# Two-layer cross-attention transformer with dense and routed expert feed-forward stages

A Trainium2 kernel in raw Bass, and a series of changes to it. Each change is traced through the code, then its result is given.

`build_schedule` writes one list of steps, `SCHEDULE`, and each engine's block walks that list in order and runs its own part of each step. The PE fills the PSUM banks `SA`, `SB`, `OB` and the two general banks `X[0]` and `X[1]`; other engines empty them. `X_COUNT` numbers every fill of the two general banks, so `x_full` and `x_read` order each fill behind the read of the fill before it. `SB_FILL` numbers the exp and hidden steps in the same way for `s_sb_used`. GpSimd loads most of the weights and computes small statistics, while SP moves the split keys and queries through DRAM into the stacked buffers `K` and `Q`.

## The inputs

The reference program's inputs, by name, type and shape:

~~~text
x: float32 [2, 256, 128]
ctx_1024: float32 [2, 512, 128]
L0_xattn_Wq: float32 [128, 128]
L0_xattn_bq: float32 [128]
L0_xattn_Wk: float32 [128, 128]
L0_xattn_bk: float32 [128]
L0_xattn_Wv: float32 [128, 128]
L0_xattn_bv: float32 [128]
L0_xattn_Wo: float32 [128, 128]
L0_xattn_bo: float32 [128]
L0_ffn_w_red: float32 [128, 16]
L0_ffn_wg: float32 [8, 16]
L0_ffn_w1: float32 [8, 128, 512]
L0_ffn_b1: float32 [8, 512]
L0_ffn_w2: float32 [8, 512, 128]
L0_ffn_b2: float32 [8, 128]
L1_xattn_wq: float32 [128, 128]
L1_xattn_wk: float32 [64, 128]
L1_xattn_wv: float32 [64, 128]
L1_xattn_wo: float32 [128, 128]
L1_xattn_ln_gamma: float32 [128]
L1_xattn_ln_beta: float32 [128]
L1_ffn_router_W: float32 [128, 15]
L1_ffn_router_b: float32 [15]
L1_ffn_sW1: float32 [128, 128]
L1_ffn_sb1: float32 [128]
L1_ffn_sW2: float32 [128, 128]
L1_ffn_sb2: float32 [128]
L1_ffn_eW1: float32 [15, 128, 128]
L1_ffn_eb1: float32 [15, 128]
L1_ffn_eW2: float32 [15, 128, 128]
L1_ffn_eb2: float32 [15, 128]
~~~

## The kernel

This version passes the check below. Parts that the changes do not touch are left out, as marked.

~~~python
from contextlib import ExitStack
import numpy as np
import concourse.bass as bass
from concourse import mybir
F32 = mybir.dt.float32
BF16 = mybir.dt.bfloat16
U32 = mybir.dt.uint32
ALU = mybir.AluOpType
ACT = mybir.ActivationFunctionType
AX = mybir.AxisListType.X
P = 128
D = 128
B = 2
R = 2
NQ = R * P
NK = 512
KT = NK // P
H = 16
DH = D // H
NG = H // 4
E0, F0, GD = 8, 512, 16
FC = F0 // P
E1 = 15
TOP = 3
QSCALE = float(1.0 / np.sqrt(DH))
LN_EPS = 1e-5
MAGIC = 1.5 * 2.0 ** 23
LOWEST = -3.0e38
MARK = 3.0e38
BLOCKS = 6
K_PART = ((0, 1, 2), (3, 5), (4,))
Q_PART = ((2, 3, 4), (0, 5), (1,))
STACK = 8 * BLOCKS
VW = DH + 1
VPAD = 32 - VW
K_PARTS = ((2, 1), (1, 1))
def value_head(layer, s):
    p, a = divmod(s, 2)
    return s if layer == 0 else 2 * (p // 2) + a
def key_group(layer, p):
    return p if layer == 0 else p // 2
ON_SCALAR = [("att_turn", 0, 0), ("att_turn", 1, 0), ("bias0", 0), ("bias0", 1), ("bias1", 0), ("bias1", 1),
    ("red0", 1), ("turn", "f0", 0), ("turn", "f0", 1), ("turn", "f1", 1), ("turn", "q0", 0), ("turn", "q0", 1),
    ("turn", "q1", 0), ("turn", "q1", 1)]
ON_GPSIMD = [("kproj", 1, 0), ("kproj", 1, 1)]
def build_schedule():
    steps = []
    def scores(u):
        steps.append(("scores", u // 4, u % 4))
        if u % 4 == 3:
            due.append(u // 4)
    def max_rows():
        while due:
            steps.append(("max_rows", due.pop(0)))
    due = []
    def attend(u, ahead=None, values=True):
        max_rows()
        if ahead is not None:
            scores(ahead)
        steps.append(("exp", u // 4, u % 4))
        if values:
            steps.append(("values", u // 4 - 1, u % 4))
    def add(*extra):
        steps.extend(extra)
    def hidden0(b, first, last):
        for n in range(first, last):
            add(("hidden0", b, n // 2, n % 2))
            yield n
    def output0(b, n):
        add(("output0", b, n // 2, n % 2))
    add(("constants",), ("stats", "q0", 0), ("w0_turn", 0), ("ctx_turn", 0), ("norm", "q0", 0), ("turn", "q0", 0),
        ("kproj", 0, 0), ("qproj", 0, 0), ("kstack", 0, 0), ("qstack", 0, 0), ("w0_turn", 1), ("vproj", 0, 0),
        ("ctx_turn", 1), ("stats", "q0", 1), ("norm", "q0", 1), ("ctx_measure",))
    for u in range(4):
        scores(u)
    add(("turn", "q0", 1), ("kproj", 0, 1), ("qproj", 0, 1))
    max_rows()
    for u in range(4, 8):
        scores(u)
    add(("kstack", 0, 1), ("vproj", 0, 1), ("qstack", 0, 1), ("residual",))
    extra = {
        0: [("load_w1", 0)], 1: [("load_w1", 1), ("load_small", 0)], 2: [("load_small", 2), ("load_small", 1)],
        3: [("load_expert", 0)], 5: [("w1_measure",), ("load_expert", 1)], 6: [("ctx_quant",), ("bias_turn",)],
        7: [("w1_quant",), ("load_expert", 2)], 8: [("wg_norm",)], 9: [("w1_turn",), ("load_expert", 3)],
        10: [("ctxq_turn", 0)], 11: [("kproj", 1, 0), ("load_expert", 4)], 12: [("load_small", 3)],
        13: [("ctxq_turn", 1), ("load_expert", 5)], 14: [("vproj", 1, 0)], 15: [("kproj", 1, 1), ("load_expert", 6)],
        16: [("kstack", 1, 0)], 17: [("vproj", 1, 1), ("load_expert", 7)],
        19: [("out_turn", 0, 0)], 20: [("att_turn", 0, 0)], 21: [("out_proj", 0, 0), ("stats", "f0", 0)],
        22: [("norm", "f0", 0), ("kstack", 1, 1)], 23: [("turn", "f0", 0)],
    }
    for u in range(24):
        attend(u, u + 8, u >= 4)
        add(*extra.get(u, []))
    extra = {1: [("red0", 0)], 3: [("logits0", 0)]}
    for n in hidden0(0, 0, 2 * E0):
        add(*extra.get(n, []))
    max_rows()
    add(("gate_exp0", 0))
    for u in range(24, 32):
        attend(u)
        if u % 2:
            output0(0, (u - 25) // 2)
    for kt in range(4):
        add(("values", 7, kt))
        output0(0, 4 + kt)
    output0(0, 8)
    add(("out_turn", 0, 1))
    output0(0, 9)
    add(("bias0", 0))
    output0(0, 10)
    add(("att_turn", 0, 1))
    output0(0, 11)
    add(("out_proj", 0, 1), ("stats", "f0", 1))
    output0(0, 12)
    add(("norm", "f0", 1))
    for n in range(13, 16):
        output0(0, n)
    add(("turn", "f0", 1), ("end0", 0), ("stats", "q1", 0), ("load_routed",))
    extra = {0: [("red0", 1), ("norm", "q1", 0)], 2: [("logits0", 1)], 4: [("quant", "q1", 0)], 5: [("turn", "q1", 0)],
             6: [("qproj", 1, 0)], 7: [("qstack", 1, 0)]}
    for n in hidden0(1, 0, 2 * E0):
        add(*extra.get(n, []))
    add(("gate_exp0", 1))
    for u in range(32, 40):
        scores(u)
        output0(1, u - 32)
        if u == 37:
            max_rows()
        if u == 35:
            add(("bias0", 1))
    extra = {40: [("end0", 1), ("stats", "q1", 1)], 41: [("norm", "q1", 1)], 43: [("quant", "q1", 1)], 44: [("turn", "q1", 1)],
             45: [("qproj", 1, 1)], 46: [("qstack", 1, 1)]}
    for u in range(32, 48):
        attend(u, u + 8 if u + 8 < 48 else None, u >= 36)
        if u < 40:
            output0(1, u - 24)
        add(*extra.get(u, []))
    extra = {48: [("norm", "o1", 0)], 49: [("quant", "o1", 0)], 50: [("att_turn", 1, 0)], 51: [("out_proj", 1, 0)],
             52: [("stats", "f1", 0)], 53: [("norm", "f1", 0)], 54: [("turn", "f1", 0)], 55: [("logits1", 0)], 56: [("pick1", 0)]}
    max_rows()
    for u in range(48, 56):
        scores(u)
        if u < 52:
            add(("values", 11, u - 48))
        if u == 52:
            add(("out_turn", 1, 0), ("stats", "o1", 0))
        if u == 53:
            max_rows()
    done = [-2, 0]
    def routed(b, units):
        for _ in range(units):
            e, half = done[0], done[1]
            if half == 0 and e + 2 <= E1:
                add(("hidden1", b, e + 2))
            if half == 1 and e >= 0:
                add(("output1", b, e))
            done[1] = 1 - half
            if half == 1:
                done[0] = e + 1
    for u in range(48, 64):
        attend(u, u + 8 if u + 8 < 64 else None, u >= 52)
        add(*extra.get(u, []))
        if u >= 56:
            routed(0, 2)
        if u == 60:
            add(("bias1", 0))
    for kt in range(4):
        add(("values", 15, kt))
        routed(0, 2)
    tail = [("out_turn", 1, 1), ("stats", "o1", 1), ("norm", "o1", 1), ("quant", "o1", 1), ("att_turn", 1, 1),
            ("out_proj", 1, 1), ("stats", "f1", 1), ("norm", "f1", 1), ("turn", "f1", 1)]
    while done[0] <= E1:
        if tail:
            add(tail.pop(0))
        routed(0, 2)
    add(*tail)
    add(("store", 0))
    done[:] = [-2, 0]
    routed(1, 2)
    add(("logits1", 1))
    routed(1, 2)
    add(("pick1", 1))
    while done[0] <= E1:
        routed(1, 2)
        if done[0] == 6:
            add(("bias1", 1))
    add(("store", 1))
    return steps
SCHEDULE = build_schedule()
X_FILLS = {
    "ctxq_turn": lambda s: [s[1]], "kproj": lambda s: [0], "vproj": lambda s: [1] if s[1] else [],
    "turn": lambda s: [int(s[1] == "q0")],
    "qproj": lambda s: [1], "bias_turn": lambda s: [0], "w1_measure": lambda s: [1],
    "w1_turn": lambda s: [1], "out_turn": lambda s: [0, 1], "att_turn": lambda s: [0],
    "out_proj": lambda s: [1], "red0": lambda s: [0], "logits0": lambda s: [1],
    "max_rows": lambda s: [0], "bias0": lambda s: [0, 1], "logits1": lambda s: [1], "bias1": lambda s: [0, 1],
    "output0": lambda s: [s[3]], "output1": lambda s: [s[2] % 2],
}
X_COUNT = {}
_seen = [0, 0]
for _s in SCHEDULE:
    for _x in X_FILLS.get(_s[0], lambda s: [])(_s):
        _seen[_x] += 1
        X_COUNT[_x, _s] = _seen[_x]
SB_FILL = {}
for _s in SCHEDULE:
    if _s[0] in ("exp", "hidden0", "hidden1"):
        SB_FILL[_s] = sum(2 if _t[0] == "exp" else 1 for _t in SB_FILL)
def outputs_before(step):
    kind, b = ("output0", "output1")[int(step[0] == "bias1")], step[1]
    return max(s[2] for s in SCHEDULE[:SCHEDULE.index(step)] if s[0] == kind and s[1] == b)
ORDER = {}
for _s in SCHEDULE:
    ORDER.setdefault(_s[0], []).append(_s)
def exp_before(step):
    done = [s for s in SCHEDULE[:SCHEDULE.index(step)] if s[0] == "exp"]
    return done[-1] if done else None
def nth(*step):
    return ORDER[step[0]].index(step) + 1
def transformer(nc, x, ctx, Wq, bq, Wk, bk, Wv, bv, Wo, bo, w_red, wg, w1, b1, w2, b2, wq1, wk1, wv1, wo1,
                gamma, beta, rW, rb, sW1, sb1, sW2, sb2, eW1, eb1, eW2, eb2, out):
    with ExitStack() as stack:
        def sb(name, shape, dt=F32):
            return stack.enter_context(nc.sbuf_tensor(name, shape, dt))
        def sem(name):
            return stack.enter_context(nc.semaphore(name))
        stack.enter_context(nc.allow_low_precision(reason="exact splits into bfloat16 parts; the shift of a softmax cancels"))
        ident = sb("ident", [P, P])
        negident = sb("negident", [P, P], BF16)
        ones = sb("ones", [P, P])
        halves = sb("halves", [P, P])
        expo = sb("expo", [P, 8])
        expo_half = sb("expo_half", [P, 8])
        xin = sb("xin", [P, B, R, D])
        xres = sb("xres", [P, B, R, D])
        bo_b = sb("bo_b", [P, D])
        gamma_b = sb("gamma_b", [P, D])
        beta_b = sb("beta_b", [P, D])
        rb_b = sb("rb_b", [P, E1])
        x1 = xres
        x2 = sb("x2", [P, B, R, D])
        x3 = xin
        hn = sb("hn", [P, B, R, D])
        hT = sb("hT", [P, B, NQ])
        att = sb("att", [P, B, R, D])
        attT = sb("attT", [P, B, NQ])
        acc = sb("acc", [P, B, R, D])
        bst = sb("bst", [P, B, R, 6])
        mv = sb("mv", [P, B, R, 2])
        vareps = sb("vareps", [P, B, R])
        rstd = sb("rstd", [P, B, R])
        sumsq = sb("sumsq", [P, B, R])
        amax = sb("amax", [P, B, R])
        ms = sb("ms", [P, B, R])
        rms = sb("rms", [P, B, R])
        mxn = sb("mxn", [P, B, R])
# ... lines 257 to 279 left out
        K = [sb("K0", [P, B, 8, NK], BF16), sb("K1", [P, B, 4, NK], BF16)]
        Q = [sb("Q", [P, B, 8, NQ], BF16)] * 2
        V = [sb("V0", [P, B, KT, H * VW + VPAD]), sb("V1", [P, B, KT, 8 * VW + VPAD])]
# ... lines 283 to 328 left out
        k_dram = [[nc.dram_tensor(f"k_dram{n}{b}", [BLOCKS, 2, 64 // (n + 1), NK], BF16, kind="Internal").ap() for b in range(B)]
                  for n in range(2)]
        q_dram = [[nc.dram_tensor(f"q_dram{n}{b}", [BLOCKS, 2, 64, NQ], BF16, kind="Internal").ap() for b in range(B)]
                  for n in range(2)]
        SA = [stack.enter_context(nc.psum_tensor(f"SA{n}", [P, 512], F32)) for n in range(3)]
        SB = [stack.enter_context(nc.psum_tensor(f"SB{n}", [P, 512], F32)) for n in range(2)]
        OB = stack.enter_context(nc.psum_tensor("OB", [P, 512], F32))
        X = [stack.enter_context(nc.psum_tensor(f"X{n}", [P, 512], F32)) for n in range(2)]
# ... lines 337 to 366 left out
        def xread(bank, *step):
            return x_read[bank], X_COUNT[bank, step]
        def xfull(bank, *step):
            return x_full[bank], X_COUNT[bank, step]
        def used(*step):
            return s_sb_used, SB_FILL[step] + (2 if step[0] == "exp" else 1)
        def split_group(g):
            return g // 8, g % 8 // NG, g % NG
        def part_buffer(step):
            return (nth(*step) - 1) % 2
        def parts_free(engine, step):
            before = nth(*step) - 2
            if before > 0:
                _, n, b = ORDER[step[0]][before - 1]
                engine.wait_ge((s_kwr if step[0] == "kproj" else s_qwr)[n][b], 16 * 3)
        def read_stack(engine, dst, dram, half, slots, done):
            cols = slice(slots.start * dram.shape[3], slots.stop * dram.shape[3])
            engine.dma_start(dst[64 * half:64 * half + STACK, slots].rearrange("r s c -> r (s c)"),
                             dram[:, half].rearrange("j (d s) c -> j d (s c)", d=DH)[:, :, cols]).then_inc(done, 16)
        def read_keys(engine, n, b, part):
            parts, groups = K_PARTS[n][b], 8 // (n + 1)
            slots = slice(part * groups // parts, (part + 1) * groups // parts)
            for a in range(2):
                read_stack(engine, K[n][:, b, :, :], k_dram[n][b], a, slots, s_kst[n][b][part])
        def read_queries(engine, n, b):
            for a in range(2):
                read_stack(engine, Q[n][:, b, :, :], q_dram[n][b], a, slice(0, 8), s_qst[n][b])
        block = stack.enter_context(nc.Block())
        @block.sync
        def _(sp):
# ... lines 397 to 403 left out
            def write_part(parts, part, blocks, dram, written):
                rows, _, cols = parts.shape
                step = blocks[1] - blocks[0] if len(blocks) > 1 else 1
                src = parts[:, part:part + 1, :].broadcast_to([rows, len(blocks), cols])
                sp.dma_start(dram[blocks[0]:blocks[-1] + 1:step].rearrange("m a r c -> (a r) m c"), src).then_inc(written, 16)
            for step in SCHEDULE:
                kind = step[0]
                if kind == "kproj":
                    _, n, b = step
                    for part in range(3):
                        sp.wait_ge(s_kp, 3 * (nth(*step) - 1) + part + 1)
                        write_part(kp[0:P // (n + 1), part_buffer(step), :, :], part, K_PART[part], k_dram[n][b], s_kwr[n][b])
                elif kind == "qproj":
                    _, n, b = step
                    for part in range(3):
                        sp.wait_ge(s_qp, 3 * (nth(*step) - 1) + part + 1)
                        write_part(qp[:, part_buffer(step), :, :], part, Q_PART[part], q_dram[n][b], s_qwr[n][b])
                elif kind == "kstack":
                    _, n, b = step
                    sp.wait_ge(s_kwr[n][b], 16 * 3)
                    read_keys(sp, n, b, 0)
                elif kind == "qstack":
                    _, n, b = step
                    if step != ("qstack", 0, 0):
                        sp.wait_ge(s_qwr[n][b], 16 * 3)
                        read_queries(sp, n, b)
                    if K_PARTS[n][b] == 2:
                        read_keys(sp, n, b, 1)
                elif kind == "max_rows":
                    n, b, g = split_group(step[1])
                    sp.wait_ge(*xread(0, *step))
                    for a in range(2):
                        row = 64 * a + STACK
                        sp.dma_start(Q[n][row:row + 1, b, 2 * g:2 * g + 2, :],
                                     nm[2 * a:2 * a + 2, step[1] % 4, :]).then_inc(s_shift[step[1] % 4], 16)
                elif kind == "store":
                    b = step[1]
                    sp.wait_ge(*xread(E1 % 2, "output1", b, E1))
                    sp.dma_start(out[b].rearrange("(r p) d -> p r d", p=P), acc[:, b, :, :]).then_inc(s_stored, 16)
            sp.wait_ge(s_stored, 16 * B)
        @block.gpsimd
        def _(pool):
            count = [0]
            def then(ins):
                count[0] += 1
                ins.then_inc(s_p, 1)
                pool.wait_ge(s_p, count[0])
            then(pool.memset(ident[:, :], 0.0))
            pool.affine_select(out=ident[:, :], in_=ident[:, :], compare_op=ALU.not_equal, fill=1.0, base=0,
                               pattern=[[-1, P]], channel_multiplier=1).then_inc(s_ident, 1)
            pool.memset(expo[:, :], -0.5).then_inc(s_vfill, 1)
            pool.memset(expo_half[:, :], 0.5).then_inc(s_vfill, 1)
            pool.memset(one_row[:, :], 1.0).then_inc(s_row, 1)
            for n in range(2):
                pool.memset(V[n][:, :, :, :].rearrange("p b k c -> p (b k c)"), 1.0).then_inc(s_vone, 1)
            pool.wait_ge(s_vfill, 2)
            for step in SCHEDULE:
                kind = step[0]
                if kind in ("load_w1", "load_small", "load_expert") and exp_before(step):
                    pool.wait_ge(*used(*exp_before(step)))
                if kind == "stats":
                    _, stage, b = step
                    pool.wait_ge(s_stats, nth(*step))
                    then(pool.tensor_scalar(vareps[:, b, :], mv[:, b, :, 1], 1.0, LN_EPS, ALU.mult, ALU.add))
                    pool.tensor_tensor(rstd[:, b, :], vareps[:, b, :], expo[:, 0:R], ALU.pow).then_inc(s_rstd, 1)
                elif kind == "norm" and step[1] in ("q1", "o1"):
                    b = step[2]
                    pool.wait_ge(s_sq, NORMQ.index(step) + 1)
                    then(pool.tensor_scalar(ms[:, b, :], sumsq[:, b, :], 1.0 / D, 1e-6, ALU.mult, ALU.add))
                    pool.tensor_tensor(rms[:, b, :], ms[:, b, :], expo[:, 0:R], ALU.pow).then_inc(s_rms, 1)
                elif kind == "kstack" and step[1:] == (0, 0):
                    pool.wait_ge(s_row, 1)
                    for n in range(2):
                        groups = 8 // (n + 1)
                        for a in range(2):
                            row = 64 * a + STACK
                            pool.dma_start(K[n][row:row + 1, :, :, :].rearrange("r b g c -> r (b g) c"),
                                           one_row[:, :].unsqueeze(1).broadcast_to([1, B * groups, NK])).then_inc(s_ones[n], 16)
                    pool.dma_start(bo_b[:, :], bo.rearrange("(o d) -> o d", o=1).broadcast_to([P, D])).then_inc(in_bo, 16)
                elif kind == "residual":
                    pool.wait_ge(in_x[0], 16)
                    pool.wait_ge(in_x[1], 16)
                    pool.wait_ge(in_bo, 16)
                    for b in range(B):
                        for r in range(R):
                            last = pool.tensor_tensor(xres[:, b, r, :], xin[:, b, r, :], bo_b[:, :], ALU.add)
                    last.then_inc(s_xres, 1)
                elif step in ON_GPSIMD:
                    _, n, b = step
                    rows, u = P // (n + 1), part_buffer(step)
                    pool.wait_ge(*xread(0, *step))
                    parts_free(pool, step)
                    pool.tensor_copy(kp[0:rows, u, 0, :], kf[0:rows, :]).then_inc(s_kp, 1)
                    pool.wait_ge(s_kp, 3 * (nth(*step) - 1) + 1)
                    then(pool.tensor_tensor(kr[0:rows, u, :], kf[0:rows, :], kp[0:rows, u, 0, :], ALU.subtract))
                    pool.tensor_copy(kp[0:rows, u, 1, :], kr[0:rows, u, :]).then_inc(s_kp, 1)
                    pool.wait_ge(s_kp, 3 * (nth(*step) - 1) + 2)
                    pool.tensor_tensor(kp[0:rows, u, 2, :], kr[0:rows, u, :], kp[0:rows, u, 1, :], ALU.subtract).then_inc(s_kp, 1)
                elif step == ("load_w1", 0):
                    pool.dma_start(w1n[:, 0, :], wq1).then_inc(in_w1n, 16)
                    pool.dma_start(w1n[0:64, 1, :], wk1).then_inc(in_w1n, 16)
                elif step == ("load_w1", 1):
                    pool.dma_start(w1n[64:128, 1, :], wv1).then_inc(in_w1n, 16)
                    pool.dma_start(w1n[:, 2, :], wo1).then_inc(in_w1n, 16)
                elif step == ("load_small", 0):
                    pool.dma_start(b1r[:, :], b1.rearrange("e (c f) -> (e c) f", c=FC)).then_inc(in_route, 16)
                    pool.dma_start(b2r[:, :], b2).then_inc(in_route, 16)
                    pool.dma_start(wgn[:, :], wg).then_inc(in_route, 16)
                elif step == ("load_small", 1):
                    pool.dma_start(wreds[:, :], w_red).then_inc(in_route, 16)
                    pool.dma_start(e1r[0:E1, :], eb1).then_inc(in_route, 16)
                    pool.dma_start(e1r[E1:E1 + 1, :], sb1.rearrange("(o d) -> o d", o=1)).then_inc(in_route, 16)
                elif step == ("load_small", 2):
                    pool.dma_start(e2r[0:E1, :], eb2).then_inc(in_route, 16)
                    pool.dma_start(e2r[E1:E1 + 1, :], sb2.rearrange("(o d) -> o d", o=1)).then_inc(in_route, 16)
                    pool.dma_start(rWs[:, :], rW).then_inc(in_route, 16)
                elif step == ("load_small", 3):
                    pool.dma_start(gamma_b[:, :], gamma.rearrange("(o d) -> o d", o=1).broadcast_to([P, D])).then_inc(in_gb, 16)
                    pool.dma_start(beta_b[:, :], beta.rearrange("(o d) -> o d", o=1).broadcast_to([P, D])).then_inc(in_gb, 16)
                    pool.dma_start(rb_b[:, :], rb.rearrange("(o d) -> o d", o=1).broadcast_to([P, E1])).then_inc(in_gb, 16)
                elif kind == "load_expert":
                    e = step[1]
                    pool.dma_start(w1s[:, e, :], w1[e]).then_inc(in_f0, 16)
                    pool.dma_start(w2s[:, e, :, :], w2[e].rearrange("(c f) d -> f c d", c=FC)).then_inc(in_f0, 16)
                elif kind == "load_routed":
                    pool.wait_ge(*used("exp", 7, 3))
                    pool.dma_start(e1w[:, 0:E1, :], eW1.rearrange("e d h -> d e h")).then_inc(in_f1, 16)
                    pool.dma_start(e1w[:, E1, :], sW1).then_inc(in_f1, 16)
                    pool.dma_start(e2w[:, 0:E1, :], eW2.rearrange("e h d -> h e d")).then_inc(in_f1, 16)
                    pool.dma_start(e2w[:, E1, :], sW2).then_inc(in_f1, 16)
                elif kind == "ctx_measure":
                    pool.wait_ge(s_csq, 2)
                    then(pool.tensor_scalar(cstat[:, 2, :], cstat[:, 0, :], 1.0 / D, 1e-6, ALU.mult, ALU.add))
# ... lines 537 to 560 left out
        def _(act):
# ... lines 562 to 566 left out
            for step in SCHEDULE:
# ... lines 568 to 572 left out
                elif kind == "ctxq_turn":
                    c = step[1]
                    act.wait_ge(x_full[c], X_COUNT[c, step])
                    act.wait_ge(s_v0_full, 2)
                    act.wait_ge(*xread(0, "kproj", 0, 1))
                    act.activation(ctxT[:, c * NK:(c + 1) * NK], X[c][:, :], ACT.Copy).then_inc(x_read[c], 1)
                elif kind == "kproj" and step in ON_GPSIMD:
# ... lines 580 to 680 left out
                elif kind == "hidden0":
                    _, b, e, q = step
                    if (b, e, q) == (0, 0, 0):
                        act.wait_ge(*xread(0, "bias_turn"))
                    if b and q == 0:
                        act.wait_ge(*xfull(1, "output0", b - 1, e, 1))
# ... lines 687 to 702 left out
        def _(dve):
            count = [0]
            def then(ins):
                count[0] += 1
                ins.then_inc(s_v, 1)
                dve.wait_ge(s_v, count[0])
            for step in SCHEDULE:
                kind = step[0]
                if kind == "w0_turn":
                    dve.wait_ge(s_w0_full, step[1] + 1)
                    if step[1] == 0:
                        dve.tensor_copy(wT[0][:, 0, :].rearrange("i (a d p) -> i a d p", a=2, d=8),
                                        SB[0][:, 0:D].rearrange("i (p a d) -> i a d p", p=8, a=2))
                        dve.tensor_scalar(wT[0][:, 1, :].rearrange("i (a d p) -> i a d p", a=2, d=8),
                                          SB[0][:, D:2 * D].rearrange("i (p a d) -> i a d p", p=8, a=2),
                                          QSCALE, None, ALU.mult).then_inc(s_wT, 1)
                        dve.wait_ge(in_bias0, 32)
                        dve.tensor_scalar(bqs[:, :], bias3[:, 0:1], QSCALE, None, ALU.mult).then_inc(s_bqs, 1)
                    else:
                        dve.tensor_copy(wT[0][:, 2:4, :].rearrange("i n o -> i (n o)"), SB[1][:, 0:2 * D]).then_inc(s_wT, 1)
                elif kind == "constants":
# ... lines 724 to 728 left out
                    dve.wait_ge(s_ident, 1)
                    dve.tensor_scalar(negident[:, :], ident[:, :], -1.0, None, ALU.mult).then_inc(s_ident, 1)
                    for t in (lg0, lg1, rep0, rep1):
                        last = dve.memset(t[:, :, :], LOWEST)
# ... lines 733 to 751 left out
                elif kind == "norm":
                    _, stage, b = step
                    src = stage_in[stage]
                    if stage == "o1":
                        dve.wait_ge(in_gb, 48)
                        dve.wait_ge(s_stats, nth("stats", stage, b))
                        for r in range(R):
                            last = dve.tensor_scalar(hn[:, b, r, :], src[:, b, r, :], mv[:, b, r, 0:1], None, ALU.subtract)
                        then(last)
                    dve.wait_ge(s_rstd, nth("stats", stage, b))
                    if stage == "o1":
                        for r in range(R):
# ... lines 764 to 795 left out
                elif kind == "kproj" and step not in ON_GPSIMD:
                    u, done = part_buffer(step), 3 * (nth(*step) - 1)
                    dve.wait_ge(s_kp, done + 1)
                    dve.scalar_tensor_tensor(kr[:, u, :], X[0][:, :], bias3[:, 1:2], kp[:, u, 0, :],
                                             ALU.add, ALU.subtract).then_inc(x_read[0], 1)
                    dve.wait_ge(*xread(0, *step))
                    dve.tensor_copy(kp[:, u, 1, :], kr[:, u, :]).then_inc(s_kp, 1)
                    dve.wait_ge(s_kp, done + 2)
                    dve.tensor_tensor(kp[:, u, 2, :], kr[:, u, :], kp[:, u, 1, :], ALU.subtract).then_inc(s_kp, 1)
                elif kind == "qproj":
                    u, done = part_buffer(step), 3 * (nth(*step) - 1)
                    dve.wait_ge(s_qp, done + 1)
                    if step[1] == 0:
                        last = dve.scalar_tensor_tensor(qr[:, u, :], X[1][:, 0:NQ], bqs[:, :], qp[:, u, 0, :],
# ... lines 810 to 814 left out
                    dve.tensor_copy(qp[:, u, 1, :], qr[:, u, :]).then_inc(s_qp, 1)
                    dve.wait_ge(s_qp, done + 2)
                    dve.tensor_tensor(qp[:, u, 2, :], qr[:, u, :], qp[:, u, 1, :], ALU.subtract).then_inc(s_qp, 1)
                elif kind == "scores":
# ... lines 819 to 838 left out
                elif kind == "ctx_quant":
# ... lines 840 to 844 left out
                    then(dve.scalar_tensor_tensor(cstat[:, 5, :], cstat[:, 5, :], 127.0, cstat[:, 3, :], ALU.mult, ALU.mult))
                    dve.tensor_scalar(cstat[:, 6, :], cstat[:, 4, :], 1.0 / 127.0, None, ALU.mult).then_inc(s_cstat, 1)
                elif kind == "wg_norm":
                    dve.wait_ge(s_wgnorm, 1)
                    then(dve.tensor_scalar(wgs[:, 1:2], wgs[:, 1:2], 1e-4, None, ALU.max))
                    then(dve.reciprocal(wgs[:, 2:3], wgs[:, 1:2]))
                    dve.tensor_scalar(wgn[:, :], wgn[:, :], wgs[:, 2:3], None, ALU.mult).then_inc(s_wgn, 1)
                elif kind == "w1_measure":
                    dve.wait_ge(in_w1n, 64)
# ... lines 854 to 890 left out
                elif kind == "att_turn" and step not in ON_SCALAR:
                    _, n, b = step
                    dve.wait_ge(x_full[0], X_COUNT[0, step])
                    if n == 0:
                        dve.wait_ge(in_bv, 16)
                        dve.tensor_scalar(attT[:, b, :], X[0][:, 0:NQ], bias3[:, 2:3], None, ALU.add).then_inc(x_read[0], 1)
                    else:
                        dve.tensor_copy(attT[:, b, :], X[0][:, 0:NQ]).then_inc(x_read[0], 1)
# ... lines 899 to 910 left out
                elif kind == "logits0":
# ... lines 912 to 920 left out
                    then(last)
                    dve.tensor_scalar(ntop0[:, b, :], top0[:, :, 0], -1.0, None, ALU.mult).then_inc(s_gate, 1)
                    then(dve.tensor_copy(rep0[:, :, 0:1], top0[:, :, 0:1]))
                    for r in range(R):
# ... lines 925 to 959 left out
                elif kind == "logits1":
# ... lines 961 to 967 left out
                    then(last)
                    dve.tensor_scalar(ntop1[:, :], top1[:, :, 0], -1.0, None, ALU.mult).then_inc(s_gate, 1)
                    then(dve.tensor_copy(rep1[:, :, 0:TOP], top1[:, :, 0:TOP]))
                    for r in range(R):
# ... lines 972 to 1005 left out
        def _(pe):
            pe.wait_ge(s_ident, 1)
            def fill(bank, step):
                n = X_COUNT[bank, step]
                if n > 1:
                    pe.wait_ge(x_read[bank], n - 1)
            for step in SCHEDULE:
# ... lines 1013 to 1051 left out
                elif kind == "turn":
# ... lines 1053 to 1055 left out
                    if stage in ("q0", "f0", "f1"):
                        pe.wait_ge(s_norm, nth("norm", stage, b))
                    else:
                        pe.wait_ge(s_quant, nth("quant", stage, b))
# ... lines 1060 to 1062 left out
                elif kind == "kproj":
# ... lines 1064 to 1068 left out
                    else:
                        pe.wait_ge(*xread(1, "w1_turn"))
                        pe.wait_ge(*xread(b, "ctxq_turn", b))
                    rows = P // (n + 1)
                    pe.matmul(X[0][0:rows, :], wT[n][:, 0, 0:rows], ctxT[:, b * NK:(b + 1) * NK],
                              start=True, stop=True).then_inc(x_full[0], 1)
                elif kind == "vproj":
# ... lines 1076 to 1080 left out
                    else:
                        fill(1, step)
                        pe.wait_ge(*xread(1, "w1_turn"))
                        pe.wait_ge(*xread(b, "ctxq_turn", b))
                        bank, full = X[1], x_full[1]
                    w = D // (n + 1)
# ... lines 1087 to 1090 left out
                elif kind == "qproj":
                    _, n, b = step
                    fill(1, step)
                    pe.wait_ge(*xread(X_FILLS["turn"](("turn", ("q0", "q1")[n]))[0], "turn", ("q0", "q1")[n], b))
                    if n == 0:
                        pe.wait_ge(s_wT, 1)
                    else:
                        pe.wait_ge(*xread(1, "w1_turn"))
                    pe.matmul(X[1][:, 0:NQ], wT[n][:, 1, :], hT[:, b, :], start=True, stop=True).then_inc(x_full[1], 1)
                elif kind == "scores":
# ... lines 1101 to 1148 left out
                elif kind == "values":
                    _, gg, kt = step
                    n, b, g = split_group(gg)
                    if kt == 0:
                        pe.wait_ge(*used("exp", gg, 3))
                        if n == 0:
                            pe.wait_ge(s_v0, b + 1)
                        else:
                            pe.wait_ge(*xread(1, "vproj", n, b))
                        if gg:
                            pe.wait_ge(s_ob_read, gg)
# ... lines 1160 to 1227 left out
                elif kind == "output0":
                    _, b, e, r = step
                    pe.wait_ge(*used("hidden0", b, e, 1))
                    fill(r, step)
                    for c in range(FC):
# ... lines 1233 to 1263 left out
                elif kind == "output1":
                    _, b, e = step
                    pe.wait_ge(*used("hidden1", b, e))
                    fill(e % 2, step)
                    n = b * (E1 + 1) + e
# ... lines 1269 to 1294 left out
_INS = ["x", "ctx_1024", "L0_xattn_Wq", "L0_xattn_bq", "L0_xattn_Wk", "L0_xattn_bk", "L0_xattn_Wv", "L0_xattn_bv",
# ... lines 1296 to 1299 left out
def kernel(**inputs):
# ... lines 1301 to 1304 left out
    for name in _INS:
        a = np.ascontiguousarray(inputs[name])
        arrays[f"in_{name}_dram"] = a
        args.append(nc.dram_tensor(f"in_{name}_dram", a.shape, mybir.dt.from_np(a.dtype), kind="ExternalInput").ap())
    args.append(nc.dram_tensor("out_0_dram", (B, NQ, D), F32, kind="ExternalOutput").ap())
# ... lines 1310 to 1313 left out
~~~

## The check

Each version is built for the chip and then run in the instruction-level simulator with its race detector on. The run must end, and the outputs must be finite and agree with the reference within bounds. A version can fail by a data race (a PSUM bank conflict among them), a semaphore race, a deadlock, NaN or inf, wrong values, a read of memory that it has not written, or a refusal by the build. The simulator fills memory that was never written with NaN and refuses most reads of bytes that still belong to an earlier tile.

## Change 1, to the kernel above

~~~diff
--- before.py
+++ after.py
@@ -80,11 +80,11 @@
     add(("kstack", 0, 1), ("vproj", 0, 1), ("qstack", 0, 1), ("residual",))
     extra = {
         0: [("load_w1", 0)], 1: [("load_w1", 1), ("load_small", 0)], 2: [("load_small", 2), ("load_small", 1)],
-        3: [("load_expert", 0)], 5: [("w1_measure",), ("load_expert", 1)], 6: [("ctx_quant",), ("bias_turn",)],
-        7: [("w1_quant",), ("load_expert", 2)], 8: [("wg_norm",)], 9: [("w1_turn",), ("load_expert", 3)],
-        10: [("ctxq_turn", 0)], 11: [("kproj", 1, 0), ("load_expert", 4)], 12: [("load_small", 3)],
-        13: [("ctxq_turn", 1), ("load_expert", 5)], 14: [("vproj", 1, 0)], 15: [("kproj", 1, 1), ("load_expert", 6)],
-        16: [("kstack", 1, 0)], 17: [("vproj", 1, 1), ("load_expert", 7)],
+        3: [("load_expert", 0)], 4: [("ctx_measure",), ("load_expert", 1)], 5: [("w1_measure",), ("load_expert", 2)],
+        6: [("ctx_quant",), ("bias_turn",), ("load_expert", 3)],
+        7: [("w1_quant",), ("load_expert", 4)], 8: [("wg_norm",), ("load_expert", 5)], 9: [("w1_turn",), ("load_expert", 6)],
+        10: [("ctxq_turn", 0), ("load_expert", 7)], 11: [("kproj", 1, 0)], 12: [("load_small", 3)], 13: [("ctxq_turn", 1)],
+        14: [("vproj", 1, 0)], 15: [("kproj", 1, 1)], 16: [("kstack", 1, 0)], 17: [("vproj", 1, 1)],
         19: [("out_turn", 0, 0)], 20: [("att_turn", 0, 0)], 21: [("out_proj", 0, 0), ("stats", "f0", 0)],
         22: [("norm", "f0", 0), ("kstack", 1, 1)], 23: [("turn", "f0", 0)],
     }
~~~

A `("ctx_measure",)` entry is added after the exp of unit 4, and `load_expert` 1 to 7 are issued at units 4 to 10. Two things are to be checked: whether each wait on `in_f0` and on `used(*exp_before(step))` can be met at the new load positions, and whether `SCHEDULE` holds `ctx_measure` only as often as the counts on `s_csq` and the accesses to `cstat` allow.

Units 4 to 10 carry `load_expert` 1 to 7. An exp of unit u has `SB_FILL` 2u, so `used(*exp_before(step))` asks `s_sb_used` for 2u + 2, from 10 to 22. Each of those exps stands ahead of its load in `SCHEDULE`, and `in_f0` still collects 32 per expert in the same order. These waits can be met.

`SCHEDULE` now holds `("ctx_measure",)` twice, since the opening list keeps its entry. On Pool the step waits for `s_csq` at 2 and then reads `cstat[:, 0, :]`, which another engine fills. When the step comes round again, that engine writes column 0 a second time. `s_csq` runs from writer to reader. The read's own increment goes to `s_p` through `then`, and its value lives in the private `count` of Pool's block, so it gives the writer nothing to wait on. The second write of `cstat` races with Pool's first read.

Pool's second run would also rewrite `cstat[:, 2, :]` behind a threshold already met. Pool must first pass `used` for unit 3 and issue two more DMAs, so the column 0 write can be met first.

Verdict: it fails with a data race.

Result: the version failed with a data race.

~~~text
RaceCondition: Single-core race (core 0)
WRITE(cstat) without proper synchronization with prior op READ(cstat) which is Pool instruction #22, but this WRITE is only synchronized with Pool instructions through #21.
Prior Instruction I-211 :  PL TensorScalarPtr wait:S[s_csq]>=2 out=[dt.float32@cstat_set+16:[[56, 128], [1, 8]]] in=[dt.float32@cstat_set:[[56, 128], [1, 8]], 0.0078125, 0.000001] op0=AluOpType.mult reverse0=False op1=AluOpType.add reverse1=False apply_transpose=False is_tensor_scalar_addr=False is_scalar_tensor_tensor=False is_tensor_tensor_scan=False negate_second_output=False  update:S[s_p]++1
[cut]
~~~

## Change 2, to the kernel above

~~~diff
--- before.py
+++ after.py
@@ -70,7 +70,7 @@
         add(("output0", b, n // 2, n % 2))
     add(("constants",), ("stats", "q0", 0), ("w0_turn", 0), ("ctx_turn", 0), ("norm", "q0", 0), ("turn", "q0", 0),
         ("kproj", 0, 0), ("qproj", 0, 0), ("kstack", 0, 0), ("qstack", 0, 0), ("w0_turn", 1), ("vproj", 0, 0),
-        ("ctx_turn", 1), ("stats", "q0", 1), ("norm", "q0", 1), ("ctx_measure",))
+        ("ctx_turn", 1), ("stats", "q0", 1), ("norm", "q0", 1))
     for u in range(4):
         scores(u)
     add(("turn", "q0", 1), ("kproj", 0, 1), ("qproj", 0, 1))
@@ -80,11 +80,11 @@
     add(("kstack", 0, 1), ("vproj", 0, 1), ("qstack", 0, 1), ("residual",))
     extra = {
         0: [("load_w1", 0)], 1: [("load_w1", 1), ("load_small", 0)], 2: [("load_small", 2), ("load_small", 1)],
-        3: [("load_expert", 0)], 5: [("w1_measure",), ("load_expert", 1)], 6: [("ctx_quant",), ("bias_turn",)],
-        7: [("w1_quant",), ("load_expert", 2)], 8: [("wg_norm",)], 9: [("w1_turn",), ("load_expert", 3)],
-        10: [("ctxq_turn", 0)], 11: [("kproj", 1, 0), ("load_expert", 4)], 12: [("load_small", 3)],
-        13: [("ctxq_turn", 1), ("load_expert", 5)], 14: [("vproj", 1, 0)], 15: [("kproj", 1, 1), ("load_expert", 6)],
-        16: [("kstack", 1, 0)], 17: [("vproj", 1, 1), ("load_expert", 7)],
+        3: [("load_expert", 0)], 4: [("ctx_measure",), ("load_expert", 1)], 5: [("w1_measure",), ("load_expert", 2)],
+        6: [("ctx_quant",), ("bias_turn",), ("load_expert", 3)],
+        7: [("w1_quant",), ("load_expert", 4)], 8: [("wg_norm",), ("load_expert", 5)], 9: [("w1_turn",), ("load_expert", 6)],
+        10: [("ctxq_turn", 0), ("load_expert", 7)], 11: [("kproj", 1, 0)], 12: [("load_small", 3)], 13: [("ctxq_turn", 1)],
+        14: [("vproj", 1, 0)], 15: [("kproj", 1, 1)], 16: [("kstack", 1, 0)], 17: [("vproj", 1, 1)],
         19: [("out_turn", 0, 0)], 20: [("att_turn", 0, 0)], 21: [("out_proj", 0, 0), ("stats", "f0", 0)],
         22: [("norm", "f0", 0), ("kstack", 1, 1)], 23: [("turn", "f0", 0)],
     }
@@ -459,8 +459,6 @@
             pool.wait_ge(s_vfill, 2)
             for step in SCHEDULE:
                 kind = step[0]
-                if kind in ("load_w1", "load_small", "load_expert") and exp_before(step):
-                    pool.wait_ge(*used(*exp_before(step)))
                 if kind == "stats":
                     _, stage, b = step
                     pool.wait_ge(s_stats, nth(*step))
~~~

`ctx_measure` moves to unit 4, `load_expert` 1 to 7 move to units 4 to 10, and the GpSimd wait on `used(*exp_before(step))` before loads goes. Two things are to be checked: whether the buffers the loads write are free, and their completions awaited by readers, without that wait, and whether `ctx_measure` at unit 4 still precedes `ctx_quant` on each engine with its inputs intact.

The deleted line only waits and increments nothing, so no other engine's count moves. Each load has its own destination: `w1s[:, e, :]` and `w2s[:, e, :, :]` are written once per expert, and `w1n` in four separate pieces. No printed step ahead of a load touches these buffers. `load_routed` has its own `pool.wait_ge(*used("exp", 7, 3))`, which stays. Readers wait on the DMAs themselves: `dve.wait_ge(in_w1n, 64)` is four times 16, `dve.wait_ge(in_gb, 48)` is three times 16, and `in_f0` still counts sixteen DMAs of 16 each, issued in the same expert order and at no later unit than before.

`ctx_measure` stands once, after the exp of unit 4, and `ctx_quant` after that of unit 6. Every engine walks `SCHEDULE` in that order. Pool reads `cstat[:, 0, :]` behind `pool.wait_ge(s_csq, 2)`, and the printed uses of `cstat` lie in these two steps alone, so nothing between the old place and the new one disturbs it. `expo` is filled before the loop begins. Neither the measuring step nor a load appears in `X_FILLS` or `SB_FILL`, so every bank count keeps its value.

Verdict: it passes the check.

Result: the version passed the check.

## Change 3, on top of change 2

~~~diff
--- before.py
+++ after.py
@@ -126,7 +126,7 @@
         output0(1, u - 32)
         if u == 37:
             max_rows()
-        if u == 35:
+        if u == 34:
             add(("bias0", 1))
     extra = {40: [("end0", 1), ("stats", "q1", 1)], 41: [("norm", "q1", 1)], 43: [("quant", "q1", 1)], 44: [("turn", "q1", 1)],
              45: [("qproj", 1, 1)], 46: [("qstack", 1, 1)]}
@@ -212,9 +212,6 @@
 ORDER = {}
 for _s in SCHEDULE:
     ORDER.setdefault(_s[0], []).append(_s)
-def exp_before(step):
-    done = [s for s in SCHEDULE[:SCHEDULE.index(step)] if s[0] == "exp"]
-    return done[-1] if done else None
 def nth(*step):
     return ORDER[step[0]].index(step) + 1
 def transformer(nc, x, ctx, Wq, bq, Wk, bk, Wv, bv, Wo, bo, w_red, wg, w1, b1, w2, b2, wq1, wk1, wv1, wo1,
~~~

`("bias0", 1)` is placed one `output0` step earlier in the second batch, and the function `exp_before` is deleted. Two things are to be checked: whether no remaining code calls `exp_before`, and whether the wait that `outputs_before` yields for `("bias0", 1)` names `output0` steps that every engine reaches before it waits on them.

In the printed kernel `exp_before` is called on two lines, both in the GpSimd loop ahead of the loads. The version it starts from has neither line, so deleting the function leaves no printed call behind.

The loop over `range(32, 40)` adds one `output0` per unit, and halves alternate. Ahead of the bias step now stand both halves of expert 0 and only `("output0", 1, 1, 0)` of expert 1. `outputs_before` returns `max(s[2] ...)`, which is 1, and so names an expert whose second half is scheduled one unit later.

On `X[1]` the fills are numbered 26 for `("output0", 1, 0, 1)`, 27 for `("bias0", 1)` and 28 for `("output0", 1, 1, 1)`. The bias step's wait on that expert, in a line left out, covers this half too, so it holds back its read of fill 27 until `x_read[1]` is 28. That value needs fill 28, and the PE's `fill(r, step)` waits for `x_read[1]` at 27 before that matmul. The count stays at 26 and neither side moves. SP goes no further than `("max_rows", 8)`, which needs fill 37 of `X[0]` and lies beyond the stalled matmul.

Verdict: it deadlocks.

Result: the version deadlocked.

~~~text
DeadlockException: Deadlock detected!
simulate(): machine quiescent with 38 timeline(s) still parked — deadlock:
  core 0 I-1453: parked on SemWait { wait: SyncWait { sync_type: semaphore, id: 130, ant_name: Some("x1_read"), wait_mode: sem_ge_imm, wait_value: Some(28), wait_reg: None }, receive_overhead_ns: 7 }
  core 0 I-1455: parked on DeviceAcquire { device: Engine { engine: DVE, component: WAIT_STAGE }, role: OTHER, parts: DeviceParts { mask: 65535, mode: 0 } }
  core 0 I-146: parked on SemWait { wait: SyncWait { sync_type: semaphore, id: 129, ant_name: Some("x0_read"), wait_mode: sem_ge_imm, wait_value: Some(37), wait_reg: None }, receive_overhead_ns: 0 }
  core 0 I-2884: parked on DeviceAcquire { device: Engine { engine: PE, component: WAIT_STAGE }, role: OTHER, parts: DeviceParts { mask: 65535, mode: 0 } }
[cut]
~~~
